# A change to a kernel

A Trainium2 kernel in raw Bass. Each change is traced through the code before it is run; then its result is given, and at the end why.

## The inputs

From the reference program:

~~~python
kernel_name = 'mk_decoder_postln_d1_seqx_r8_9d1c9c'
~~~

The reference program's inputs, by name, type and shape:

~~~text
x: float32 [4, 256, 512]
ctx_4096: float32 [4, 1601, 512]
mask_1x1xSxS2_ff0: float32 [1, 1, 256, 1601]
L0_attn_w_gate: float32 [1376, 512]
L0_attn_w_up: float32 [1376, 512]
L0_attn_w_down: float32 [512, 1376]
L0_xattn_Wq: float32 [4096, 512]
L0_xattn_Wk: float32 [1024, 512]
L0_xattn_Wv: float32 [1024, 512]
L0_xattn_Wo: float32 [512, 4096]
L0_xattn_q_norm_w: float32 [128]
L0_xattn_k_norm_w: float32 [128]
L0_ffn_route_w: float32 [8, 512]
L0_ffn_A: float32 [8, 16, 512]
L0_ffn_Bw: float32 [8, 512, 16]
~~~

## The kernel

This version passes the check below. Parts that the changes do not touch are left out, as marked.

~~~python
from contextlib import ExitStack
from dataclasses import dataclass
import concourse.bass as bass
from concourse import mybir
from concourse.alu_op_type import AluOpType as ALU
ACT = mybir.ActivationFunctionType
F32 = mybir.dt.float32
BF16 = mybir.dt.bfloat16
F32R = mybir.dt.float32r
U32 = mybir.dt.uint32
P = 128
B, S, D = 4, 256, 512
KV = 1601
I = 1376
H, G, HD = 32, 8, 128
E, R = 8, 16
T = B * S
TT = T // P
CT = D // P
# ... lines 20 to 24 left out
IP = (I + P - 1) // P * P
IC = (I + P - 1) // P
# ... lines 27 to 32 left out
AT_ABS = 5760
AT_R0 = 16768
AT_R1 = 28032
AT_C = 39296
AT_X = 43904
AT_S = 46976
AT_P = 49728
# ... lines 40 to 63 left out
    def wait(self, behind=0):
# ... lines 65 to 67 left out
class Chip:
    def __init__(self, nc, ctx):
# ... lines 70 to 72 left out
        self.raw = self.at("raw", [P, IC * D], AT_RAW)[:]
# ... lines 74 to 78 left out
    def at(self, name, shape, place, dt=F32):
        return self.nc.alloc_sbuf_tensor_at(name, shape, dt, offset=SBUF_START + 4 * place)
    def small(self, name, shape, dt=F32):
# ... lines 82 to 84 left out
        place = self.small_at
        self.small_at += (n + 7) // 8 * 8
        assert self.small_at <= AT_END
        return self.at(name, shape, place, dt)
# ... lines 89 to 100 left out
def gate_and_up(chip, abs_s, xT, WgT, WuT, pS, keys):
# ... lines 102 to 104 left out
    w_hi = [chip.at(f"w_hi{m}", [P, CT, IP], place, F32R) for m, place in enumerate((AT_R0, AT_R1))]
    w_lo = [chip.at(f"w_lo{m}", [P, CT, IP], place + CT * IP, F32R) for m, place in enumerate((AT_R0, AT_R1))]
    x_raw = chip.at("x_raw", [P, 2, CT, P], AT_X)
    x_hi = chip.at("x_hi", [P, 2, CT, P], AT_X + 2 * D, F32R)
    x_lo = chip.at("x_lo", [P, 2, CT, P], AT_X + 4 * D, F32R)
    s_sb = chip.at("s_sb", [P, 2, I], AT_S)
    p_sb = chip.at("p_sb", [P, 2, I], AT_P)
# ... lines 112 to 122 left out
    def sync(sp):
        def load_x(t, s):
            sp.dma_start(x_raw[:, s], cols(xT)[:, :, bass.ds(t * P, P)]).then_inc(x_in[s], 16)
        def store_p(t, s):
            sp.wait_ge(p_done, done(t))
            sp.dma_start(pS[t], p_sb[:, s]).then_inc(p_out[s], 16)
# ... lines 129 to 158 left out
    def scalar(act):
# ... lines 160 to 167 left out
        for n in range(2 * CT):
            act.wait_ge(w_in[n % RAW], 16 * (n // RAW + 1))
            act.copy(w_hi[n // CT][:, n % CT, 0:I], w_raw[:, n % RAW, :]).then_inc(w_hi_done, 1)
            if n == 0:
                split_x(0, 0, 0)
        silu(0, 0)
        split_x(1, 1, 0)
        silu(1, 1)
        with act.Fori(1, TT // 2) as i:
            for s in range(2):
                split_x(2 * i + s, s, i)
                silu(2 * i + s, s)
    def vector(dve):
        for n in range(2 * CT):
            dve.wait_ge(w_hi_done, n + 1)
            dve.tensor_tensor(w_lo[n // CT][:, n % CT, 0:I], w_raw[:, n % RAW, :],
                              w_hi[n // CT][:, n % CT, 0:I].bitcast(F32), ALU.subtract).then_inc(w_lo_done, 1)
        def absolute(t, s):
            dve.wait_ge(s_done, done(t))
            dve.tensor_scalar(abs_s[:, t, :].bitcast(U32), s_sb[:, s].bitcast(U32),
                              0x7FFFFFFF, None, ALU.bitwise_and).then_inc(abs_done, 1)
        def gate(t, s, i):
            dve.wait_ge(u_done, done(t))
            dve.wait_ge(p_out[s], landed(i - 1))
            dve.tensor_tensor(p_sb[:, s], u_ps, s_sb[:, s], ALU.mult).then_inc(p_done, 1)
        with dve.Fori(0, TT // 2 - 1) as i:
            for s in range(2):
                absolute(2 * i + s, s)
                gate(2 * i + s, s, i)
        absolute(TT - 2, 0)
        gate(TT - 2, 0, TT // 2 - 1)
        absolute(TT - 1, 1)
        keys.early["split_key_weights"](dve)
        gate(TT - 1, 1, TT // 2 - 1)
    def tensor(pe):
        with pe.Fori(0, TT // 2) as i:
            for s in range(2):
                t = 2 * i + s
                pe.wait_ge(x_lo_done, done(t))
                for m, free, ready in ((0, s_done, g_done), (1, p_done, u_done)):
                    pe.wait_ge(free, done(t - 1))
                    for c in range(CT):
                        pe.wait_ge(w_lo_done, CT * m + c + 1)
                        for b in range(GB):
                            w = slice(b * GW, min((b + 1) * GW, I))
                            last = product(pe, (g_ps, u_ps)[m][:, w], x_hi[:, s, c], x_lo[:, s, c],
                                           w_hi[m][:, c, w], w_lo[m][:, c, w], c == 0, c == CT - 1)
                    last.then_inc(ready, 1)
    def open_counts(eng, which):
        if which == "sync":
            begin_dma(eng, *x_in, *p_out)
        if which == "gpsimd":
            begin(eng, x_lo_done)
        if which == "scalar":
            begin(eng, x_hi_done, s_done)
        if which == "vector":
            begin(eng, p_done, abs_done)
        if which == "tensor":
            begin(eng, g_done, u_done)
    return Stage(sync, gpsimd, scalar, vector, tensor, {"open": open_counts})
def key_banks(chip, s):
    return chip.psum[:, 2 * s:2 * s + 2, :].rearrange("p b n -> p (b n)")
def transpose_keys(pe, chip, k_sb, first, s):
    banks = key_banks(chip, s % 3)
    pe.wait_ge(chip.sem("k_sb_done"), done(first + s))
    for g in range(G):
        last = pe.transpose(banks[:, g * P:(g + 1) * P], k_sb[:, g * HD:(g + 1) * HD], chip.ident)
    last.then_inc(chip.sem("kT_done"), 1)
def wait_keys_stored(eng, chip):
    for s in range(2):
        eng.wait_ge(chip.sem(f"v_out{s}"), landed((KT - 1 - s) // 2))
        eng.wait_ge(chip.sem(f"kT_out{s}"), landed((KT - 1 - s) // 2))
def keys_and_values(chip, abs_s, k_sb, WkT, WvT, ctxT, kS, vS, down):
    sem, psum = chip.sem, chip.psum
    N = G * HD
    NB = N // 512
    RING = 3
    STEPS = KT // RING - 1
    assert KT == RING * (STEPS + 1)
    CHUNKS = 2 * NB * CT
    SLOTS = IC - 1
# ... lines 249 to 265 stand in the diff
    var = chip.small("var", [P, RING, G])
    rstd = chip.small("rstd", [P, RING, G])
    bit = chip.small("bit", [P, TT], U32)
    cand = chip.small("cand", [P, TT], U32)
    less = chip.small("less", [P, TT])
    below = chip.small("below", [P, TT], U32)
    thr = chip.small("thr", [P, TT], U32)
    n_less = chip.small("n_less", [P, TT])
    need = chip.small("need", [P, TT])
    equal = flags[:, 0]
    w_in = [sem(f"kvw_in{s}") for s in range(SLOTS)]
    w_hi_done, w_lo_done = sem("kvw_hi_done"), sem("kvw_lo_done")
    c_in = [sem(f"c_in{s}") for s in range(RING)]
    c_hi_done, c_lo_done = sem("c_hi_done"), sem("c_lo_done")
    k_done, v_done, kT_done = sem("k_done"), sem("v_done"), sem("kT_done")
    ssq_done, var_done, rstd_done = sem("ssq_done"), sem("var_done"), sem("rstd_done")
    k_sb_done, v_sb_done, kT_sb_done = sem("k_sb_done"), sem("v_sb_done"), sem("kT_sb_done")
    v_half, v_half_sb = sem("v_half"), sem("v_half_sb")
    v_out = [sem(f"v_out{s}") for s in range(2)]
    kT_out = [sem(f"kT_out{s}") for s in range(2)]
    chain = sem("bit_chain")
    pool_passed, dve_passed, sp_passed = sem("pool_passed_k"), sem("dve_passed_k"), sem("sp_passed_k")
    def k_banks(s):
        return key_banks(chip, s)
    v_bank = NB * RING
    v_ps = psum[:, v_bank:v_bank + NB, :].rearrange("p b n -> p (b n)")
    BODY = 2 * RING
    TRIPS = STEPS // 2
    LAST = KT - 1
    def tiles(eng, step, trips=TRIPS, stop=KT):
        with eng.Fori(0, trips) as i:
            for s in range(BODY):
                step(i, s)
        for t in range(BODY * trips, stop):
            step(t // BODY, t % BODY)
    def fresh(i, s):
        t = BODY * i + s
        return (LAST_KEY, KT * P - NK) if isinstance(i, int) and t == LAST else (t * P, 0)
    def is_tile(i, s):
        return not isinstance(i, int) or BODY * i + s < KT
    def c_source(i, s):
        return first_c if isinstance(i, int) and BODY * i + s == 0 else c_raw[:, s % RING]
    def load_w(sp, n):
        j = n % (CHUNKS // 2) // CT
        sp.dma_start(w_raw[:, n % SLOTS], cols(sources[n // (CHUNKS // 2)])[:, n % CT, j * 512:(j + 1) * 512]
                     ).then_inc(w_in[n % SLOTS], 16)
    def load_c(sp, i, s):
        sp.wait_ge(c_lo_done, done(BODY * i + s - RING))
        sp.dma_start(c_raw[:, s % RING], cols(ctxT)[:, :, bass.ds(fresh(i, s)[0], P)]).then_inc(c_in[s % RING], 16)
    def first_loads(sp):
        sp.dma_start(first_c, cols(ctxT)[:, :, 0:P]).then_inc(c_in[0], 16)
        for n in range(SLOTS):
            load_w(sp, n)
    def loads(sp):
        for t in range(1, RING):
            load_c(sp, 0, t)
        for n in range(SLOTS, CHUNKS):
            sp.wait_ge(w_lo_done, n - SLOTS + 1)
            load_w(sp, n)
    def sync(sp):
        def store(i, s):
            t, r = BODY * i + s, s % 2
            start, old = fresh(i, s)
            at = bass.ds(start + old, P - old)
            sp.wait_ge(v_sb_done, done(t))
            sp.dma_start(vS[at, :], v_sb[old:P, r]).then_inc(v_out[r], 16)
            wait_apart(sp, kT_sb_done, done(t), sp_passed)
            sp.dma_start(kS[:, :, at].rearrange("g d k -> d g k"),
                         kT_sb[:, r].rearrange("d (g k) -> d g k", g=G)[:, :, old:P]).then_inc(kT_out[r], 16)
        def step(i, s):
            if is_tile(i, s + RING):
                load_c(sp, i, s + RING)
            store(i, s)
        sp.wait_ge(w_lo_done, CHUNKS)
        sp.wait_ge(c_lo_done, done(0))
        for s in range(2):
            sp.wait_ge(sem(f"p_out{s}"), landed(TT // 2 - 1))
        down.early["first_loads"](sp)
        tiles(sp, step, TRIPS - 1)
    def gpsimd(pool):
        def split_c(i, s):
            pool.wait_ge(c_hi_done, done(BODY * i + s))
            pool.tensor_tensor(c_lo[s % RING][:], c_source(i, s), c_hi[s % RING][:].bitcast(F32),
# ... lines 349 to 362 left out
    def scalar(act):
        def split_c(i, s):
            act.wait_ge(c_in[s % RING], landed(2 * i + s // RING))
            act.wait_ge(v_done, done(BODY * i + s - RING))
            act.copy(c_hi[s % RING][:], c_source(i, s)).then_inc(c_hi_done, 1)
        split_c(0, 0)
        for n in range(CHUNKS):
# ... lines 370 to 377 left out
            act.copy(w_hi[m][:, j, n % CT], w_raw[:, n % SLOTS]).then_inc(w_hi_done, 1)
        def squares(i, s):
# ... lines 380 to 382 left out
            for g in range(G):
                at = slice(g * HD, (g + 1) * HD)
                last = act.activation(square[:, at], k_banks(s % RING)[:, at], ACT.Square,
# ... lines 386 to 411 left out
        act.copy(v_sb[:, s % 2, 512:N], psum[:, v_bank + 1, :]).then_inc(v_sb_done, 1)
        down.early["split_w"](act, range(2, 5))
        turned(i, s)
    def split_weights(dve, chunks):
        for n in chunks:
            m, j = n // (CHUNKS // 2), n % (CHUNKS // 2) // CT
            dve.wait_ge(w_hi_done, n + 1)
            dve.tensor_tensor(w_lo[m][:, j, n % CT], w_raw[:, n % SLOTS], w_hi[m][:, j, n % CT].bitcast(F32),
# ... lines 420 to 466 left out
            for m in range(trip_tiles):
                norm_keys(2 * i + m // BODY, m % BODY)
                for q in range(trip_bits * TT * m // trip_tiles, trip_bits * TT * (m + 1) // trip_tiles):
                    find_bit(q)
            assert bits.n == per_trip
        bits.base, bits.n = first, per_trip * trips
        counts, parts = last_bits * TT, 4
        total, spread = counts + TT + parts * TT, last_tiles - 2
        for m in range(last_tiles - 1):
            norm_keys(2 * trips + m // BODY, m % BODY)
            for q in range(total * min(m, spread) // spread, total * min(m + 1, spread) // spread):
                if q < counts:
                    find_bit(q)
                elif q < counts + TT:
                    if q == counts:
                        bits.wait()
                    count(thr, q - counts, n_less)
                else:
                    if q == counts + TT:
                        bits.wait()
                        bits.done(dve.tensor_scalar(need[:], n_less[:], -1.0, float(DROP), ALU.mult, ALU.add))
                    choose((q - counts - TT) // parts, (q - counts - TT) % parts)
        bits.wait()
        down.early["gates"](dve, 0, 0)
        down.early["split_gates"](dve, 0, 0)
        down.early["split_w_rest"](dve, 0)
        norm_keys(LAST // BODY, LAST % BODY)
    def tensor(pe):
        def project(i, s, which, out, blocks=range(NB), first=False):
            for j in blocks:
                for c in range(CT):
                    if first:
                        pe.wait_ge(w_lo_done, CT * (NB * which + j) + c + 1)
                    last = product(pe, out[:, j * 512:(j + 1) * 512], c_hi[s % RING][:, c], c_lo[s % RING][:, c],
                                   w_hi[which][:, j, c], w_lo[which][:, j, c], c == 0, c == CT - 1)
            return last
        def keys(i, s, first=False):
            pe.wait_ge(c_lo_done, done(BODY * i + s))
            pe.wait_ge(kT_sb_done, done(BODY * i + s - RING))
            project(i, s, 0, k_banks(s % RING), range(NB), first).then_inc(k_done, 1)
        def values(i, s, first=False):
            pe.wait_ge(v_sb_done, done(BODY * i + s - 1))
            project(i, s, 1, v_ps, range(NB), first).then_inc(v_done, 1)
        def step(i, s):
            keys(i, s + 1)
            transpose_keys(pe, chip, k_sb, BODY * i, s)
            values(i, s + 1)
        pe.wait_ge(sem("s_done"), done(TT - 1))
        pe.wait_ge(sem("ident_done"), 3)
        keys(0, 0, True)
        values(0, 0, True)
        pe.wait_ge(sem("p_done"), done(TT - 1))
        tiles(pe, step, TRIPS, LAST - 1)
        i, s = LAST // BODY, LAST % BODY
        keys(i, s)
        transpose_keys(pe, chip, k_sb, BODY * i, s - 1)
        pe.wait_ge(v_sb_done, done(LAST - 1))
        project(i, s, 1, v_ps, range(1)).then_inc(v_half, 1)
        pe.wait_ge(kT_sb_done, done(LAST - 1))
        down.early["transpose_gates"](pe, 0, 0)
        project(i, s, 1, v_ps, range(1, NB)).then_inc(v_done, 1)
    def open_counts(eng, which):
        if which == "sync":
            begin_dma(eng, *c_in, *v_out, *kT_out)
        if which == "gpsimd":
            begin(eng, c_lo_done, var_done, rstd_done)
        if which == "scalar":
            begin(eng, c_hi_done, ssq_done, v_sb_done, kT_sb_done)
        if which == "vector":
            begin(eng, k_sb_done)
        if which == "tensor":
            begin(eng, k_done, v_done, kT_done)
    return Stage(sync, gpsimd, scalar, vector, tensor, {
        "open": open_counts, "first_loads": first_loads, "loads": loads,
        "split_key_weights": lambda dve: split_weights(dve, range(CHUNKS // 2))})
def down_and_norm(chip, keep, x1T_hi, x1T_lo, x, WdT, pS, x1S, k_sb, queries):
    sem, psum, ident = chip.sem, chip.psum, chip.ident
    w_raw = chip.raw.rearrange("p (c n) -> p c n", c=IC)
    w_hi = chip.at("wd_hi", [P, IC, D], AT_R0, F32R)
    w_lo = chip.at("wd_lo", [P, IC, D], AT_R0 + IC * D, F32R)
# ... lines 547 to 553 stand in the diff
    stats = chip.small("stats_d", [P, 2, 6])
    mv = chip.small("mv_d", [P, 2, 2])
    rstd = chip.small("rstd_d", [P, 2])
    w_in = sem("wd_in")
    p_in = [sem(f"pd_in{s}") for s in range(2)]
    x_in = [sem(f"xd_in{s}") for s in range(2)]
    w_hi_done, w_pads, p_pads = sem("wd_hi_done"), sem("w_pads"), sem("p_pads")
    w_even, w_odd = sem("wd_lo_even"), sem("wd_lo_odd")
    chain = sem("chain_d")
    h_done, hT_done = sem("h_done"), sem("hT_done")
    hT_hi_done, hT_lo_done = sem("hT_hi_done"), sem("hT_lo_done")
    down_done, mv_done, rstd_done = sem("down_done"), sem("mv_done"), sem("rstd_done_d")
    x1_done, x1T_done, x1T_hi_done, x1T_lo_done = (sem("x1_done"), sem("x1T_done"), sem("x1T_hi_done"),
                                                   sem("x1T_lo_done"))
    x1_out = [sem(f"x1_out{s}") for s in range(2)]
    dve_passed = sem("dve_passed_d")
    def hT_ps(s):
        return psum[:, 3 * s:3 * s + 3, :].rearrange("p b n -> p (b n)")[:, 0:GN]
    def y_ps(s):
        return psum[:, 6 + s, :]
    FIRST, LAST = 1, TT - 4
    def steps(eng, step):
        step(0, 0)
        with eng.Fori(0, (LAST - FIRST + 1) // 2) as i:
            for m in range(FIRST, FIRST + 2):
                step(i, m)
        for m in range(LAST + 1, TT):
            step(0, m)
    def is_tile(i, m):
        return not isinstance(i, int) or 0 <= 2 * i + m < TT
    def rows(n):
        return P if n < IC - 1 else IR
    def wait_w_lo(eng, n):
        eng.wait_ge(w_odd if n % 2 else w_even, n // 2 + 1)
    def wait_all_w_lo(eng):
        wait_w_lo(eng, IC - 2)
        wait_w_lo(eng, IC - 1)
    def load_p(sp, t, s):
        sp.dma_start(p_sb[:, s, 0:I], pS[t]).then_inc(p_in[s], 16)
    def load_x(sp, t, s):
        sp.dma_start(x_sb[:, s], x[bass.ds(t * P, P), :]).then_inc(x_in[s], 16)
    def first_loads(sp):
        full = (IC - 1) * P
        sp.dma_start(w_raw[:, 0:IC - 1], cols(WdT[0:full, :])).then_inc(w_in, 16)
        sp.dma_start(w_raw[0:IR, IC - 1], WdT[full:I, :]).then_inc(w_in, 16)
        for s in range(2):
            load_p(sp, s, s)
            load_x(sp, s, s)
    def sync(sp):
        def store(i, m):
            sp.wait_ge(x1_done, done(2 * i + m))
            sp.dma_start(x1S[bass.ds((2 * i + m) * P, P), :], x1_sb[:, m % 2]).then_inc(x1_out[m % 2], 16)
        def step(i, m):
            if isinstance(i, int) and m == LAST + 1:
                wait_all_w_lo(sp)
                queries.early["first_loads"](sp)
            if is_tile(i, m + 2):
                sp.wait_ge(hT_done, done(2 * i + m))
                load_p(sp, 2 * i + m + 2, m % 2)
            if is_tile(i, m - 1):
                store(i, m - 1)
                if is_tile(i, m + 1):
                    load_x(sp, 2 * i + m + 1, (m + 1) % 2)
        steps(sp, step)
        store(0, TT - 1)
    def pad(pool):
        pool.memset(p_sb[:, :, I:GN], 0.0).then_inc(p_pads, 1)
    def gpsimd(pool):
        def root(i, m):
            s = m % 2
            pool.wait_ge(mv_done, done(2 * i + m))
            pool.tensor_tensor(rstd[:, s:s + 1], mv[:, s, 1:2], chip.minus_half[:, 0:1], ALU.pow
                               ).then_inc(rstd_done, 1)
        pool.wait_ge(h_done, done(0))
        for n in range(1, IC, 2):
            pool.wait_ge(w_hi_done, n + 1)
            pool.tensor_tensor(w_lo[0:rows(n), n], w_raw[0:rows(n), n], w_hi[0:rows(n), n].bitcast(F32), ALU.subtract
                               ).then_inc(w_odd, 1)
        def step(i, m):
            if is_tile(i, m - 1):
# ... lines 634 to 636 left out
    def split_w(act, tiles):
        for n in tiles:
            if n == 0:
                act.wait_ge(w_in, 32)
            act.copy(w_hi[0:rows(n), n], w_raw[0:rows(n), n]).then_inc(w_hi_done, 1)
# ... lines 642 to 661 left out
    def gates(dve, i, m):
        dve.wait_ge(p_in[m % 2], landed(i + m // 2))
        dve.tensor_tensor(p_sb[:, m % 2, 0:I], p_sb[:, m % 2, 0:I], keep[:, 2 * i + m], ALU.mult
# ... lines 665 to 669 left out
    def split_w_rest(dve, n):
        dve.wait_ge(w_hi_done, n + 1)
        dve.tensor_tensor(w_lo[0:rows(n), n], w_raw[0:rows(n), n], w_hi[0:rows(n), n].bitcast(F32), ALU.subtract
                          ).then_inc(w_even, 1)
    def vector(dve):
# ... lines 675 to 698 left out
        dve.memset(w_hi[IR:P, IC - 1, :].bitcast(F32), 0.0).then_inc(w_pads, 1)
# ... lines 700 to 715 left out
        before, per_trip, trips = own.n, 6, (LAST - FIRST + 1) // 2
# ... lines 717 to 727 left out
    def transpose_gates(pe, i, m):
# ... lines 729 to 732 left out
        for c in range(IC):
            last = pe.transpose(hT_ps(m % 2)[:, c * P:(c + 1) * P], p_sb[:, m % 2, c * P:(c + 1) * P], ident)
        last.then_inc(hT_done, 1)
    def tensor(pe):
        def down(i, m, tiles):
            for c in tiles:
# ... lines 739 to 746 left out
                last = product(pe, y_ps(m % 2), hT_hi[m % 2][:, k], hT_lo[m % 2][:, k], w_hi[:, c], w_lo[:, c],
# ... lines 748 to 794 left out
def queries(chip, x1T_hi, x1T_lo, WqT, qn, kn, qS, attention):
    sem, psum, ident = chip.sem, chip.psum, chip.ident
    HG = H // G
    W = HG * HD
# ... lines 799 to 801 left out
    w_raw = chip.raw[:, 0:2 * CT * W].rearrange("p (r c n) -> p r c n", r=2, c=CT)
    SLOT = ((AT_S, AT_S + CT * W), (AT_R0, AT_R0 + CT * W))
    w_hi = [chip.at(f"wq_hi{r}", [P, CT, W], SLOT[r][0], F32R) for r in range(2)]
    w_lo = [chip.at(f"wq_lo{r}", [P, CT, W], SLOT[r][1], F32R) for r in range(2)]
    square = chip.at("square_q", [P, 2, W], AT_R0 + 2 * CT * W)
    q_sb = chip.at("q_sb", [P, 4, W], AT_R0 + 2 * CT * W + 2 * W)
    qT_sb = chip.at("qT_sb", [P, 4, W], AT_R0 + 2 * CT * W + 6 * W)
# ... lines 809 to 816 left out
    q_done, ssq_done, var_done, rstd_done = sem("q_done"), sem("ssq_q"), sem("var_done_q"), sem("rstd_done_q")
# ... lines 818 to 836 left out
    def load_w(sp, group, r):
        sp.dma_start(w_raw[:, r], cols(WqT)[:, :, bass.ds(group * W, W)]).then_inc(w_in[r], 16)
# ... lines 839 to 876 left out
    def split_hi(act, i, r, c):
        act.wait_ge(w_in[r], landed(i))
        act.wait_ge(q_done, done(BODY * i + TT * (r + 1) - 1 - BODY))
        act.copy(w_hi[r][:, c], w_raw[:, r, c]).then_inc(w_hi_done, 1)
    def squares(act, i, s):
# ... lines 882 to 884 left out
        for h in range(HG):
            last = act.activation(square[:, s % 2, h * HD:(h + 1) * HD], psum[:, bank(i, s), h * HD:(h + 1) * HD],
# ... lines 887 to 903 left out
    def split_lo(dve, i, r, c):
        dve.wait_ge(w_hi_done, done(CT * (2 * i + r) + c))
        dve.tensor_tensor(w_lo[r][:, c], w_raw[:, r, c], w_hi[r][:, c].bitcast(F32), ALU.subtract
# ... lines 907 to 920 left out
                              rstd[:, s % TT].unsqueeze(2).to_broadcast((P, HG, HD)), ALU.mult
                              ).then_inc(q_sb_done, 1)
        def turned(i, s):
            n = BODY * i + s
            dve.wait_ge(qT_done, done(n))
            dve.wait_ge(qT_out[s % 4], landed(BODY // 4 * i + s // 4 - 1))
            dve.tensor_scalar(qT_sb[:, s % 4], psum[:, bank(i, s)], w_qk[:, 0:1], None, ALU.mult
                              ).then_inc(qT_sb_done, 1)
        def step(i, s):
            if 1 <= s % TT <= CT and not last_group(i, s):
                split_lo(dve, i + s // TT, 1 - s // TT, s % TT - 1)
            norm(i, s)
            if last_trip(i):
                attention.early["vector"](dve, s - TT)
            turned(i, s)
        dve.wait_ge(w_qk_done, 1)
        steps(dve, step)
    def project(pe, i, s):
        i, s = (i + 1, s - BODY) if s >= BODY else (i, s)
        r, t = s // TT, s % TT
        pe.wait_ge(qT_sb_done, done(BODY * i + s - (4 if last_group(i, s) else TT)))
        for c in range(CT):
            if t == 0:
                pe.wait_ge(w_lo_done, done(CT * (2 * i + r) + c))
            at = slice(t * P, (t + 1) * P)
            last = product(pe, psum[:, bank(i, s)], x1T_hi[:, c, at], x1T_lo[:, c, at], w_hi[r][:, c], w_lo[r][:, c],
                           c == 0, c == CT - 1)
        last.then_inc(q_done, 1)
    def tensor(pe):
        def step(i, s):
            ahead = upcoming(i, s)
            if ahead is not None:
                project(pe, i, ahead)
            pe.wait_ge(q_sb_done, done(BODY * i + s))
            for h in range(HG):
                last = pe.transpose(psum[:, bank(i, s), h * P:(h + 1) * P], q_sb[:, s % 4, h * HD:(h + 1) * HD], ident)
            last.then_inc(qT_done, 1)
            if last_trip(i):
                attention.early["tensor"](pe, s - TT)
        project(pe, 0, 2)
        pe.wait_ge(sem("x1T_lo_done"), done(TT - 1))
        steps(pe, step)
    def open_counts(eng, which):
        if which == "sync":
            begin_dma(eng, *w_in, *qT_out)
        if which == "gpsimd":
            begin(eng, var_done, rstd_done)
        if which == "scalar":
            begin(eng, w_hi_done, ssq_done)
        if which == "vector":
            begin(eng, w_lo_done, q_sb_done, qT_sb_done)
        if which == "tensor":
            begin(eng, q_done, qT_done)
    return Stage(sync, gpsimd, scalar, vector, tensor, {
        "open": open_counts, "first_loads": first_loads, "norm_weights": norm_weights, "project": project,
        "split_first_hi": split_first_hi, "split_first_lo": split_first_lo, "squares": squares})
def attention(chip, mask, qS, kS, vS, oS, output):
    sem, psum, ident, raw = chip.sem, chip.psum, chip.ident, chip.raw
    ITEMS = B * G
    UNITS = 2 * ITEMS
    QT = 4
    QW = QT * P
    SB, SW = 4, 402
    KP = SB * SW
    PP = (KV + P - 1) // P * P
    NT = (KV + P - 1) // P
    KR = KV - (NT - 1) * P
    LAG = 3
    TB = 3
    RING = 4
    BODY = 4
    TRIPS = UNITS // BODY
    AT = {0: 1, 2: 2, 5: 3, 10: 0}
    INVERT_AT = {0: 0, 3: 1, 5: 2, 8: 3}
    BY_VECTOR = sorted((at + 1 + LAG) % NT for at in AT)
    BY_SCALAR = [kt for kt in range(NT) if kt not in BY_VECTOR]
    assert NT * BODY % RING == 0 and KP >= KV + KV % 2
    ends = [0, KP, KP + NT * HD, KP + NT * HD + 2 * QW]
    k_raw, v_raw, q_raw = (raw[:, a:b] for a, b in zip(ends, ends[1:]))
    minus_mask = chip.at("minus_mask", [P, S // P, KP], AT_ABS)
# ... lines 1001 to 1008 stand in the diff
    v_lo = pair("v_lo", (NT * HD,), 47104, AT_R1 + QT * PP)
    pT_hi = chip.at("pT_hi", [P, RING, QW], 36352, F32R)
    pT_lo = chip.at("pT_lo", [P, RING, QW], AT_R1 - RING * QW, F32R)
    o_sb = chip.at("o_sb", [P, 2, QW], 51456)
    t_min = chip.small("t_min", [P, 2 * QT])
    p_sum = chip.small("p_sum", [P, 2 * QT])
    p_inv = chip.small("p_inv", [P, 2 * QT])
    def t_bank(m):
        return psum[:, SB + m % (NT * BODY) % TB, :]
    mask_in, k_in, q_in, v_in = (sem(name) for name in ("mask_in", "k_in", "q_in", "v_in"))
    pads, mask_done = sem("pads_a"), sem("mask_done")
    kq_hi, kq_lo = sem("kq_hi"), sem("kq_lo")
    v_hi_done, v_lo_done = sem("v_hi_done"), sem("v_lo_done")
    s_done = sem("s_done_a")
    t_done, e_done, inv_done, p_done = sem("t_done"), sem("e_done"), sem("inv_done"), sem("p_done_a")
    pT_done, pT_lo_done = sem("pT_done"), sem("pT_lo_done")
    pT_hi_act, pT_hi_dve = sem("pT_hi_act"), sem("pT_hi_dve")
    pv_done = sem("pv_done")
    o_done = sem("o_done")
    o_out = [sem(f"o_out{s}") for s in range(2)]
    pool_passed, dve_passed = sem("pool_passed_a"), sem("dve_passed_a")
    o_ps = psum[:, SB + TB, :]
    def banked(ap):
        return ap.rearrange("p (b n) -> p b n", b=SB)
    def rows(kt):
        return P if kt < NT - 1 else KR
    def schedule(eng, position):
        with eng.Fori(0, TRIPS - 1) as i:
            for u in range(BODY):
                for kt in range(NT):
                    position(i, u, kt)
        for u in range(BODY):
            for kt in range(NT):
                position(TRIPS - 1, u, kt)
    def last_trip(i):
        return isinstance(i, int) and i == TRIPS - 1
    def exists(i, u):
        return u < BODY or not last_trip(i)
    def scored(u, kt):
        return (u + 1, AT[kt]) if AT[kt] else (u + 2, 0)
    def transposed(u, kt):
        return (u, kt + LAG) if kt + LAG < NT else (u + 1, kt + LAG - NT)
    def tile(i, u, j):
        return QT * (BODY * i + u) + j
    def key_step(i, u, kt):
        return NT * (BODY * i + u) + kt
    def share_step(i, u, kt, share):
        return len(share) * (BODY * i + u) + share.index(kt)
    def split(raw, hi, lo, at):
        return raw[at], [x[at] for x in hi], [x[at] for x in lo]
    def keys(blocks):
        return split(banked(k_raw), [x[:, :, 0:SW] for x in k_hi], [x[:, :, 0:SW] for x in k_lo], (slice(0, P), blocks))
    def columns(a, b):
        return slice(0, P), slice(a, b)
    KQ = [keys(slice(0, SB // 2)), keys(slice(SB // 2, SB)), split(q_raw, q_hi, q_lo, columns(0, 2 * QW))]
    V = [split(v_raw, v_hi, v_lo, columns(0, NT * HD // 2)), split(v_raw, v_hi, v_lo, columns(NT * HD // 2, NT * HD))]
    SPLIT_AT = {1: 0, 4: 1, 9: 2}
    def splits(i, u, kt, kq, v):
        if kt not in SPLIT_AT:
            return
        if u % 2 and not last_trip(i):
            kq(2 * i + u // 2 + 2, u // 2 % 2, SPLIT_AT[kt])
        if not u % 2 and SPLIT_AT[kt] < len(V) and not (last_trip(i) and u):
            v(2 * i + u // 2 + 1, (u // 2 + 1) % 2, SPLIT_AT[kt])
    def load_kq(sp, item):
        sp.dma_start(k_raw[:, 0:KV], kS[item % G, :, bass.ds(item // G * KV, KV)]).then_inc(k_in, 16)
        sp.dma_start(q_raw, qS[item]).then_inc(q_in, 16)
    def load_v(sp, item):
        sp.dma_start(v_raw[:, 0:(NT - 1) * HD].rearrange("p (t d) -> p t d", d=HD),
                     vS[bass.ds(item // G * KV, KV - KR), bass.ds(item % G * HD, HD)
                        ].rearrange("(t p) d -> p t d", p=P)).then_inc(v_in, 16)
    def load_last_v(sp, item):
        sp.dma_start(v_raw[0:KR, (NT - 1) * HD:NT * HD],
                     vS[bass.ds(item // G * KV + (KV - KR), KR), bass.ds(item % G * HD, HD)]
                     ).then_inc(v_in, 16)
    def first_loads(sp):
        load_kq(sp, 0)
        for r in range(S // P):
            sp.dma_start(minus_mask[:, r, 0:KV], mask[r * P:(r + 1) * P, :]).then_inc(mask_in, 16)
        load_v(sp, 0)
# ... lines 1089 to 1128 left out
    def normalize(pool, i, u, j):
        at = p_sb[u % 2][:, j, 0:KV]
# ... lines 1131 to 1174 left out
    def exp(act, i, u, j):
        n = QT * (u % 2) + j
        at = p_sb[u % 2][:, j, 0:KV]
        act.wait_ge(t_done, done(tile(i, u, j)))
        act.activation(at, at, ACT.Exp, bias=t_min[:, n:n + 1], scale=-1.0, accum_out=p_sum[:, n:n + 1]
                       ).then_inc(e_done, 1)
# ... lines 1181 to 1220 left out
    def subtract_mask(dve, i, u, j, spare=0):
        n = QT * (u % 2) + j
        wait_apart(dve, s_done, done(tile(i, u, j)), dve_passed)
        dve.tensor_tensor_reduce(banked(p_sb[u % 2][:, j, 0:KP]), psum[:, 0:SB, 0:SW],
# ... lines 1225 to 1263 left out
                invert(dve, i, u + 1, INVERT_AT[kt])
            if kt in AT and exists(i, scored(u, kt)[0]):
                subtract_mask(dve, i, *scored(u, kt))
            if exists(i, transposed(u, kt)[0]):
                split_p(i, *transposed(u, kt))
            if last_trip(i) and u >= BODY - 2:
                output.early["vector"](dve, u - BODY, kt)
        for kt in range(LAG):
            split_p(0, 0, kt)
        schedule(dve, position)
    def score(pe, i, u, j):
        slot, q = u // 2 % 2, slice(QW * (u % 2) + P * j, QW * (u % 2) + P * (j + 1))
        if j == 0 and u % 2 == 0:
            pe.wait_ge(kq_lo, done(len(KQ) * (2 * i + u // 2 + 1) - 1))
        pe.wait_ge(t_done, done(tile(i, u, j) - 1))
        for b in range(SB):
            last = product(pe, psum[:, b, 0:SW], q_hi[slot][:, q], q_lo[slot][:, q],
                           k_hi[slot][:, b, 0:SW], k_lo[slot][:, b, 0:SW], True, True)
        last.then_inc(s_done, 1)
    def early_tensor(pe, s):
        if s == 1:
            pe.wait_ge(sem("qT_sb_done"), done(TT * (G - 1) - 1))
        if 1 <= s < 5:
            score(pe, 0, 0, s - 1)
        if s == 6:
            score(pe, 0, 1, 0)
    def tensor(pe):
        def transpose_p(i, u, kt):
            m, n = NT * u + kt, key_step(i, u, kt)
            if kt == 0:
                pe.wait_ge(p_done, done(tile(i, u, QT - 1)))
            pe.wait_ge(pT_lo_done, done(n - 1 if m % (NT * BODY) == 0 else n - TB))
            for j in range(QT):
                last = pe.transpose(t_bank(m)[0:rows(kt), P * j:P * (j + 1)],
                                    p_sb[u % 2][:, j, P * kt:P * kt + rows(kt)], ident)
            last.then_inc(pT_done, 1)
        def weigh_values(i, u, kt):
            m, n, slot = NT * u + kt, key_step(i, u, kt), u // 2 % 2
            r, d = rows(kt), slice(HD * kt, HD * (kt + 1))
            if kt == 0:
                pe.wait_ge(v_lo_done, done(len(V) * (2 * i + u // 2 + 1) - 1))
                pe.wait_ge(o_done, done(BODY * i + u - 1))
            pe.wait_ge(pT_lo_done, done(n))
            product(pe, o_ps, v_hi[slot][0:r, d], v_lo[slot][0:r, d], pT_hi[0:r, m % RING], pT_lo[0:r, m % RING],
                    kt == 0, kt == NT - 1).then_inc(pv_done, 1)
        def position(i, u, kt):
            if kt in AT and exists(i, scored(u, kt)[0]):
                score(pe, i, *scored(u, kt))
            weigh_values(i, u, kt)
            if exists(i, transposed(u, kt)[0]):
                transpose_p(i, *transposed(u, kt))
        pe.wait_ge(sem("qT_sb_done"), done(TT * G - 1))
        for kt in range(LAG):
            transpose_p(0, 0, kt)
        schedule(pe, position)
    def open_counts(eng, which):
        if which == "sync":
            begin_dma(eng, k_in, q_in, v_in, *o_out)
        if which == "gpsimd":
            begin(eng, v_lo_done, p_done)
        if which == "scalar":
            begin(eng, kq_hi, v_hi_done, e_done, pT_hi_act, o_done)
        if which == "vector":
            begin(eng, kq_lo, t_done, inv_done, pT_hi_dve, pT_lo_done)
        if which == "tensor":
            begin(eng, s_done, pT_done, pv_done)
    return Stage(sync, gpsimd, scalar, vector, tensor, {
        "open": open_counts, "first_loads": first_loads, "last_v": last_v, "gpsimd": early_gpsimd,
        "scalar": early_scalar, "vector": early_vector, "tensor": early_tensor})
def wait_attention_stored(eng, chip):
    for s in range(2):
        eng.wait_ge(chip.sem(f"o_out{s}"), landed(B * H // 2 - 1))
def output_and_experts(chip, oS, x1S, WoT, AT, routeT, BwT, out):
    sem, psum, ident, raw = chip.sem, chip.psum, chip.ident, chip.raw
    QUADS = H // 4
    JOINT = 2 * QUADS
    STEPS = TT * QUADS
    WR, OR = 3, 4
    W = 4 * P
    RING = 3
# ... lines 1344 to 1354 stand in the diff
    wh_sb = chip.at("wh_sb", [P, 2, E * R], 18048 + 6 * D)
    whT_sb = chip.at("whT_sb", [P, 2, P], 18048 + 6 * D + 2 * P)
    expert_in = chip.at("expert_in", [P, CT, E * R + E], 37376)
    expert_out = chip.at("expert_out", [P, D], 38016)
    x1_sb = chip.at("x1_in", [P, 2, D], 47488)
    x2T_sb = chip.at("x2T_sb", [P, 2, D], 47488 + 2 * D)
    out_sb = chip.at("out_sb", [P, 2, D], 47488 + 4 * D)
    stats = chip.small("stats", [P, 2, TT, 6])
    mv = chip.small("mv", [P, 2, TT, 2])
    rstd = chip.small("rstd_f", [P, 2, TT])
    rank = chip.small("rank", [P, E])
    best = chip.small("best", [P, TT])
    ranked = chip.small("ranked", [P, TT, E])
    first = chip.small("first", [P, TT])
    route = chip.small("route", [P, TT, E])
    w_in = [sem(f"wo_in{s}") for s in range(WR)]
    o_in = [sem(f"o_in{s}") for s in range(OR)]
    x1_in, expert_loaded, consts = [sem(f"x1_in{s}") for s in range(2)], sem("expert_loaded"), sem("consts")
    w_hi_done, w_lo_done = sem("wo_hi_done"), sem("wo_lo_done")
    o_hi_done, o_lo_done = sem("o_hi_done"), sem("o_lo_done")
    step_done = sem("step_done")
    chain = sem("chain_f")
    mv_done = [sem(f"mv_done_f{k}") for k in range(2)]
    rstd_done = [sem(f"rstd_done_f{k}") for k in range(2)]
    x2_done = sem("x2_done")
    x2T_done, x2T_sb_done, h_done, wh_done = sem("x2T_done"), sem("x2T_sb_done"), sem("h_done_f"), sem("wh_done")
    whT_done, whT_sb_done, f_done = sem("whT_done"), sem("whT_sb_done"), sem("f_done")
    out_done, out_out = sem("out_done"), [sem(f"out_out{s}") for s in range(2)]
    SUM, NORM, TURN, LOGITS, TURN_BACK, EXPERT, END = range(7)
    def summed(t):
        return JOINT if t < 2 else JOINT + (t - 1) * QUADS
    def phase(n, t):
        return n - summed(t) - (2 if t == 1 else 0)
    def y_bank(t):
        return psum[:, t % 3, :]
    x2T_ps, h_ps, whT_ps, f_ps = (psum[:, 3 + k, :] for k in range(4))
    SLOTS = range(STEPS + END + 1)
    def tile(n):
        return (n % 2, n // 2) if n < JOINT else (n // QUADS, n % QUADS)
    def load_w(sp, n):
        sp.dma_start(w_raw[:, n % WR], cols(WoT)[:, 2 * n:2 * n + 2, :]).then_inc(w_in[n % WR], 16)
    def load_o(sp, n):
        t, c = tile(n)
        sp.dma_start(o_raw[:, n % OR], oS[t // 2 * QUADS + c, t % 2]).then_inc(o_in[n % OR], 16)
    def load_x1(sp, t):
        sp.dma_start(x1_sb[:, t % 2], x1S[t * P:(t + 1) * P, :]).then_inc(x1_in[t % 2], 16)
    def first_loads(sp):
        for n in range(WR):
            load_w(sp, n)
            load_o(sp, n)
        load_o(sp, WR)
    def sync(sp):
        for s in range(2):
            sp.wait_ge(sem(f"x1_out{s}"), landed(TT // 2 - 1))
        for n in SLOTS:
            if n == 2:
                sp.dma_start(expert_in[:, :, 0:E * R], cols(AT)).then_inc(expert_loaded, 16)
                sp.dma_start(expert_in[:, :, E * R:E * R + E], cols(routeT)).then_inc(expert_loaded, 16)
                sp.dma_start(expert_out[:], BwT).then_inc(expert_loaded, 16)
            if n + WR < JOINT:
                sp.wait_ge(w_lo_done, n + 1)
                load_w(sp, n + WR)
            if n + OR < STEPS:
                if tile(n + OR) == (TT - 2, 0):
                    wait_attention_stored(sp, chip)
                sp.wait_ge(o_lo_done, n + 1)
                load_o(sp, n + OR)
            for t in range(TT):
                if n == summed(t) - QUADS // 2:
                    if t >= 2:
                        sp.wait_ge(mv_done[0], t - 1)
                    load_x1(sp, t)
                if phase(n, t) == END:
                    sp.wait_ge(out_done, t + 1)
                    sp.dma_start(out[t * P:(t + 1) * P, :], out_sb[:, t % 2]).then_inc(out_out[t % 2], 16)
        for s in range(2):
            sp.wait_ge(out_out[s], 16 * (TT // 2))
    def gpsimd(pool):
        for e in range(E):
            pool.memset(rank[:, e:e + 1], float(E - e)).then_inc(consts, 1)
# ... lines 1435 to 1444 left out
    def split_hi(act, n):
        if n < JOINT:
            act.wait_ge(w_in[n % WR], 16 * (n // WR + 1))
            act.copy(w_hi[n // 2][:, n % 2 * 2:n % 2 * 2 + 2], w_raw[:, n % WR]).then_inc(w_hi_done, 1)
# ... lines 1449 to 1451 left out
        act.copy(o_hi[:, n % RING], o_raw[:, n % OR]).then_inc(o_hi_done, 1)
# ... lines 1453 to 1466 left out
    def split_lo(dve, n):
        if n < JOINT:
            at = slice(n % 2 * 2, n % 2 * 2 + 2)
            dve.wait_ge(w_hi_done, n + 1)
            dve.tensor_tensor(w_lo[n // 2][:, at], w_raw[:, n % WR], w_hi[n // 2][:, at].bitcast(F32), ALU.subtract
                              ).then_inc(w_lo_done, 1)
        dve.wait_ge(o_hi_done, n + 1)
        dve.tensor_tensor(o_lo[:, n % RING], o_raw[:, n % OR], o_hi[:, n % RING].bitcast(F32), ALU.subtract
# ... lines 1475 to 1529 left out
    def tensor(pe):
        def multiply(n):
# ... lines 1532 to 1536 left out
            for h in range(4):
# ... lines 1538 to 1540 left out
                last = product(pe, y_bank(t), o_hi[:, r, q], o_lo[:, r, q], w_hi[c][:, h], w_lo[c][:, h],
# ... lines 1542 to 1576 left out
def decoder_layer(nc, x, xT, ctxT, mask, WgT, WuT, WdT, WqT, WkT, WvT, WoT, qn, kn, routeT, AT, BwT, out):
# ... lines 1578 to 1580 left out
    x1S = nc.dram_tensor("x1", (T, D), F32).ap()
    qS = nc.dram_tensor("queries", (B, G, HD, H // G, S), F32).ap()
    oS = nc.dram_tensor("attended", (B * H // 4, S // P, HD, 4 * P), F32).ap()
    with ExitStack() as whole:
        chip = Chip(nc, whole)
        abs_s = chip.at("abs_s", [P, TT, I], AT_ABS)
        k_sb = chip.at("k_sb", [P, G * HD], AT_X + 2 * D)
        x1T_hi = chip.at("x1T_hi", [P, CT, T], AT_R1, F32R)
        x1T_lo = chip.at("x1T_lo", [P, CT, T], AT_R1 + CT * T, F32R)
# ... lines 1590 to 1648 left out
def kernel(x, ctx_4096, mask_1x1xSxS2_ff0, L0_attn_w_gate, L0_attn_w_up, L0_attn_w_down, L0_xattn_Wq, L0_xattn_Wk,
# ... lines 1650 to 1653 left out
    def transposed(a, rows):
        return np.ascontiguousarray(np.asarray(a).reshape(rows, -1).T)
    x = np.asarray(x).reshape(T, D)
    arrays = {
        "x": np.ascontiguousarray(x),
        "xT": transposed(x, T),
# ... lines 1660 to 1663 left out
        "WdT": transposed(L0_attn_w_down, D),
# ... lines 1665 to 1667 left out
        "WoT": transposed(L0_xattn_Wo, D),
# ... lines 1669 to 1672 left out
        "BwT": np.ascontiguousarray(np.asarray(L0_ffn_Bw).transpose(0, 2, 1).reshape(E * R, D)),
# ... lines 1674 to 1677 left out
    out = nc.dram_tensor("out", (T, D), F32, kind="ExternalOutput").ap()
    decoder_layer(nc, out=out, **args)
    r = run_bass_kernel_spmd(nc, [{name + "_in": a for name, a in arrays.items()}], core_ids=[0])
    return r.results[0]["out"].reshape(B, S, D)
~~~

## The check

Each version is built for the chip and then run in the instruction-level simulator with its race detector on. The run must end, and the outputs must be finite and agree with the reference within bounds. A version can fail by a data race, a semaphore race, a deadlock, NaN or inf, wrong values, a read of memory that it has not written, or a refusal by the build. The simulator fills memory that was never written with NaN and refuses most reads of bytes that still belong to an earlier tile.

## Change 1, to the kernel above

~~~diff
--- before.py
+++ after.py
@@ -249,17 +249,18 @@
     raw = chip.raw.rearrange("p (r n) -> p r n", r=IC)
     w_raw, first_c = raw[:, 0:SLOTS], raw[:, SLOTS].rearrange("p (c n) -> p c n", c=CT)
     sources = (WkT, WvT)
-    w_hi = [chip.at(f"kvw_hi{m}", [P, NB, CT, 512], place, F32R) for m, place in enumerate((AT_R0, AT_R1))]
+    W_AT = (AT_R0, AT_R1 + 64)
+    w_hi = [chip.at(f"kvw_hi{m}", [P, NB, CT, 512], place, F32R) for m, place in enumerate(W_AT)]
     w_lo = [chip.at(f"kvw_lo{m}", [P, NB, CT, 512], place + NB * CT * 512, F32R)
-            for m, place in enumerate((AT_R0, AT_R1))]
+            for m, place in enumerate(W_AT)]
     TAIL = 2 * NB * CT * 512
     flags = chip.at("flags", [P, 2, I], AT_R0 + TAIL, BF16)
     order = chip.at("order", [P, I], AT_R0 + TAIL + I)
     c_raw = chip.at("c_raw", [P, RING, CT, P], AT_C)
-    HI_AT, LO_AT = (5, 6, 3), (7, 8, 4)
-    c_hi = [chip.at(f"c_hi{s}", [P, CT, P], AT_C + 512 * HI_AT[s], F32R) for s in range(RING)]
-    c_lo = [chip.at(f"c_lo{s}", [P, CT, P], AT_C + 512 * LO_AT[s], F32R) for s in range(RING)]
-    square = chip.at("square", [P, N], AT_X)
+    SLOT_AT = (AT_C + 5 * 512 + 8, AT_C + 7 * 512 + 24, AT_C + 3 * 512)
+    c_hi = [chip.at(f"c_hi{s}", [P, CT, P], SLOT_AT[s], F32R) for s in range(RING)]
+    c_lo = [chip.at(f"c_lo{s}", [P, CT, P], SLOT_AT[s] + 512, F32R) for s in range(RING)]
+    square = chip.at("square", [P, N], AT_X + 4 * 512)
     v_sb = chip.at("v_sb", [P, 2, N], AT_S)
     kT_sb = chip.at("kT_sb", [P, 2, N], AT_P)
     ssq = chip.small("ssq", [P, RING, G])
@@ -547,7 +548,7 @@
     GN = IC * P
     hT_hi = [chip.at(f"hT_hi{s}", [P, GN], AT_C + GN * s, F32R) for s in range(2)]
     hT_lo = [chip.at(f"hT_lo{s}", [P, GN], AT_C + GN * (2 + s), F32R) for s in range(2)]
-    p_sb = chip.at("pd_sb", [P, 2, GN], AT_R1 + 2 * CT * T)
+    p_sb = chip.at("pd_sb", [P, 2, GN], AT_R1 + 2 * CT * T + P)
     x_sb = chip.at("xd_sb", [P, 2, D], AT_X + 2 * 1024)
     y_sb = chip.at("yd_sb", [P, 2, D], AT_SMALL - 2 * D)
     x1_sb = chip.at("x1_sb", [P, 2, D], AT_X + 1024)
@@ -1001,8 +1002,8 @@
     p_sb = [chip.at("p_even", [P, QT, PP], 9088), chip.at("p_odd", [P, QT, PP], AT_R1)]
     def pair(name, shape, *places):
         return [chip.at(f"{name}{s}", [P, *shape], place, F32R) for s, place in enumerate(places)]
-    k_hi = pair("k_hi", (SB, 512), AT_C, AT_R0)
-    k_lo = pair("k_lo", (SB, 512), AT_C + SB * 512, AT_R0 + SB * 512)
+    k_hi = pair("k_hi", (SB, 512), AT_C, AT_R0 - 40)
+    k_lo = pair("k_lo", (SB, 512), AT_C + SB * 512, AT_R0 - 40 + SB * 512)
     q_hi = pair("q_hi", (2 * QW,), AT_C + 2 * SB * 512, AT_R0 + 2 * SB * 512)
     q_lo = pair("q_lo", (2 * QW,), AT_C + 2 * SB * 512 + 2 * QW, 48768)
     v_hi = pair("v_hi", (NT * HD,), 45440, 49792)
@@ -1344,11 +1345,12 @@
     LEAD = RING - 1
     w_raw = raw[:, 0:WR * 2 * D].rearrange("p (r h n) -> p r h n", r=WR, h=2)
     o_raw = raw[:, WR * 2 * D:WR * 2 * D + OR * W].rearrange("p (r n) -> p r n", r=OR)
-    QUAD_AT = (AT_C, AT_C + 8 * D, AT_ABS, AT_ABS + 8 * D, AT_ABS + 16 * D, 25088, 25088 + 8 * D, 25088 + 16 * D)
+    QUAD_AT = (AT_C - 88, AT_C + 8 * D - 24, AT_ABS - 64, AT_ABS + 8 * D - 48, AT_ABS + 16 * D - 8,
+               24832 + 256 - 80, 25088 + 8 * D - 56, 25088 + 16 * D - 40)
     w_hi = [chip.at(f"wo_hi{c}", [P, 4, D], QUAD_AT[c], F32R) for c in range(QUADS)]
     w_lo = [chip.at(f"wo_lo{c}", [P, 4, D], QUAD_AT[c] + 4 * D, F32R) for c in range(QUADS)]
-    o_hi = chip.at("o_hi", [P, RING, W], 22016, F32R)
-    o_lo = chip.at("o_lo", [P, RING, W], 22016 + RING * W, F32R)
+    o_hi = chip.at("o_hi", [P, RING, W], 21888, F32R)
+    o_lo = chip.at("o_lo", [P, RING, W], 21888 + RING * W, F32R)
     y1_sb = chip.at("y1_sb", [P, 2, D], 18048)
     y2_sb = chip.at("y2_sb", [P, 2, D], 18048 + 2 * D)
     x2_sb = chip.at("x2_sb", [P, 2, D], 18048 + 4 * D)
~~~

### Trace

1. Hunks in order.
   - Keys: the value weights `kvw_hi1`/`kvw_lo1` move up 64 words. `c_hi`/`c_lo` move to `SLOT_AT`. `square` moves from `AT_X` to `AT_X + 4 * 512`.
   - Down: `pd_sb` moves up `P` = 128 words.
   - Attention: `k_hi1`/`k_lo1` move down 40 words.
   - Output: the eight `QUAD_AT` places shift down, and `o_hi`/`o_lo` start at 21888 instead of 22016.
   - No semaphore, shape, loop, dtype or PSUM bank changes.

2. Constants in 4-byte words: P=128, D=512, CT=4, T=1024, I=1376, IC=11, IP=1408, NB=2, N=1024. `AT_R0`=16768, `AT_R1`=28032, `AT_C`=39296, `AT_X`=43904, `AT_S`=46976. All shifts are whole fp32 words, so each start stays at a multiple of 4 bytes, as the Trainium skill's SBUF page asks of an fp32 operand.

3. Value weights: each of hi and lo is 2·4·512 = 4096 words. `kvw_hi1` takes 28096..32192 and `kvw_lo1` takes 32192..36288. Does `pd_sb` still clear them? It matters because `down.early["first_loads"](sp)` fills it during the keys stage. It now starts at 28032+8192+128 = 36352 and ends at 36352+2816 = 39168, below `AT_C`. The 64 words between 36288 and 36352 are free. Both weight tensors stay inside the old up-projection region 28032..39296. The ACT wait for that reuse lies in left-out lines 370 to 377, so nothing is claimed of it.

4. Context splits, as offsets from `AT_C`:
   - `c_raw` 0..1536
   - slot 2: hi 1536..2048, lo 2048..2560
   - slot 0: hi 2568..3080, lo 3080..3592
   - slot 1: hi 3608..4120, lo 4120..4632

   They are disjoint. But 4632 is past 4608, so `c_lo1` takes the first 24 words of `AT_X`.

5. Who else uses 43904..43928? The gate stage has `x_raw` there (AT_X..AT_X+1024, slot 0). Old `square` also began at `AT_X`, but it has moved away. `k_sb` begins at AT_X+1024. Pool writes `c_lo1` after `pool.wait_ge(c_hi_done, ...)`, and ACT's copy into `c_hi1` follows all of ACT's `split_x` calls in its program order. Whether pool reads slot 0 of `x_raw` just before is in left-out lines. No printed line makes this a fault.

6. `square` is now 45952..46976, that is AT_X+2048..AT_X+3072. In the gate stage this is exactly `x_lo` (`AT_X + 4 * D`). Can ACT overwrite `x_lo` before PE has read it? `squares` reads `k_banks`, filled by `keys(0, 0, True)`, which PE issues after every gate and up product. The Trainium skill's TensorE page states that matmuls start and complete in program order, so a result of `k_done` stands after the last read of `x_lo`. `k_sb` at AT_X+1024..2048 is disjoint from `square`. Against the earlier stage the move holds.

7. Against the next stage: which down buffers are filled while keys still run? The down hunk's context prints `x_sb = chip.at("xd_sb", [P, 2, D], AT_X + 2 * 1024)`, unchanged. That is 43904+2048 = 45952, with 2·512 = 1024 words, ending at 46976. This is byte for byte the new `square`. Before the change `square` took AT_X..AT_X+1024, apart from it.

8. When is `xd_sb` written? In the keys `sync`, SP waits `w_lo_done` ≥ CHUNKS, `c_lo_done` ≥ done(0) and `p_out[s]`, then calls `down.early["first_loads"](sp)`, before `tiles(sp, step, TRIPS - 1)`. `first_loads` in `down_and_norm` ends with
   `for s in range(2): load_p(sp, s, s); load_x(sp, s, s)`,
   and `load_x` is `sp.dma_start(x_sb[:, s], x[bass.ds(t * P, P), :]).then_inc(x_in[s], 16)`. So rows 0..255 of x land in 45952..46976 near the start of the keys stage.

9. When is `square` written? ACT issues `act.activation(square[:, at], k_banks(s % RING)[:, at], ACT.Square, ...)` for g = 0..7, covering columns 0..1024, once per key tile.
   - First tile: it can run around the time SP's waits are satisfied. None of SP's three waits names `ssq_done`, `k_done` or any ACT write of `square`.
   - Middle tile: it runs with the DMA possibly landed and nothing having consumed it. SP's `store` and `load_c` do not touch x.
   - Last tile: it runs still before the down stage consumes x.

   Could ACT be waiting on `x_in`? Its head wait is left out, but a wait for that load before the first square would not help, because the squares would then destroy loaded data that the down stage needs. Waiting on the other side, SP would have to hold the load until the last squares, and the printed `sync` does not.

10. Consequence: a DMA write and ACT writes of the same bytes, with no order between them, for at least the first key tiles. Even where the DMA lands first, later squares replace x tiles 0 and 1, which feed the residual, so values would be wrong as well. Does `load_x` get repeated for tiles 0 and 1? In down's `sync`, `load_x(sp, 2 * i + m + 1, ...)` starts at m=1, loading tile 2, so there is no refill.

11. Remaining places.
    - `k_hi1` 16728..18776 and `k_lo1` 18776..20824: `p_even` ends at 9088+6656 = 15744 and `q_hi1` starts at 20864, so both are clear.
    - Quads: 39208..43304 and 43368..47464 (`x1_in` at 47488); 5696..9792, 9808..13904 and 13944..18040 (`y1_sb` at 18048); 25008..29104, 29128..33224 and 33240..37336 (`expert_in` at 37376).
    - `o_hi`/`o_lo` 21888..24960, after `whT_sb` at 21632 and after `q_hi1`'s end at 21888. `o_raw` uses 5120 words of raw, so quad 2 at 5696 stays beyond it if `raw` starts at 128; the constant is not printed.

12. Ranking: the one clear fault is `square` over `xd_sb`. It is met in the keys stage on every schedule, since no wait orders the two writers, and the race detector sees it before any output is compared. On a chip, wrong values would be the later symptom. The forecast is a data race on 45952..46976 between SP's `load_x` DMA and ACT's squares.

Verdict before the run: it fails with a data race (chance of passing: 4 in 100).

### Result

The version failed with a data race.

~~~text
RaceCondition: Single-core race (core 0)
WRITE(xd_sb_132) without proper synchronization with prior op WRITE(square_151) which is Activation instruction #43, but this WRITE is only synchronized with Activation instructions through #42. The current op is SDMA packets on HWDGE queue of SP (qSPDynamicHW) engines 0,1,2,3,4,5,6,7,8,9,10,11,12,13,14,15 (#48 on engine 0).
Prior Instruction I-1950 : ACT Activation wait:S[ssq_done]>=R[Activation_tmp_1947] out=[dt.float32@square_151_set:[[1024, 128], [1, 128]], dt.float32@ssq_154_set:[[24, 128], [1, 1]]] in=[dt.float32@banks_set:[[4096, 128], [1, 128]], 0, 1, 0] func=ActivationFunctionType.Square 
Current Instruction I-302 :  SP DMACopy out=[dt.float32@xd_sb_132_set:[[1024, 128], [1, 512]]] in=[dt.float32@x_in_set:[[512, 128], [1, 512]]] queue=qSPDynamicHW mode=Copy oob_is_err=True cce_op=AluOpType.bypass single_packet=False ant_dge_precooked=True  update:S[xd_in0]+=16
~~~

## Trying a fix

Steps 7 to 10 found this: `xd_sb_132` (I-302, SP) and `square_151` (I-1950, ACT) share 45952..46976. Restoring `square` to `AT_X` also needs `c_lo1` out of its first 24 words; moving all context places down 24 keeps the new layout's gaps.

~~~diff
--- before.py
+++ after.py
@@ -257,9 +257,10 @@
     flags = chip.at("flags", [P, 2, I], AT_R0 + TAIL, BF16)
     order = chip.at("order", [P, I], AT_R0 + TAIL + I)
-    c_raw = chip.at("c_raw", [P, RING, CT, P], AT_C)
-    SLOT_AT = (AT_C + 5 * 512 + 8, AT_C + 7 * 512 + 24, AT_C + 3 * 512)
+    C_AT = AT_C - 24
+    c_raw = chip.at("c_raw", [P, RING, CT, P], C_AT)
+    SLOT_AT = (C_AT + 5 * 512 + 8, C_AT + 7 * 512 + 24, C_AT + 3 * 512)
     c_hi = [chip.at(f"c_hi{s}", [P, CT, P], SLOT_AT[s], F32R) for s in range(RING)]
     c_lo = [chip.at(f"c_lo{s}", [P, CT, P], SLOT_AT[s] + 512, F32R) for s in range(RING)]
-    square = chip.at("square", [P, N], AT_X + 4 * 512)
+    square = chip.at("square", [P, N], AT_X)
     v_sb = chip.at("v_sb", [P, 2, N], AT_S)
     kT_sb = chip.at("kT_sb", [P, 2, N], AT_P)
~~~

`square` takes 43904..44928, clear of `k_sb` and `xd_sb`; `c_lo1` ends exactly at 43904. `c_raw` starts at 39272, after `pd_sb` ends at 39168. Its first 24 words are old weight padding past column I, and their first load follows the `p_out` waits. `c_hi2` stays clear of `hT_hi0`. The remaining risk is a left-out wait or a second fault among the other moved places, which looks small. Chance of passing: 86 in 100.

The patched version passed the check.

The pass confirms that the moved context places and the returned `square` satisfy the check; the patched version was not run on a chip. The patch cures the overlap itself and adds no wait. It gives up the change's move of `square` and keeps the gaps between the context slots. No run tested the return of `square` without the 24-word shift, so the shift's necessity rests on arithmetic, and no further place shows as needing mending.

## Why change 1 failed

The rule comes from the code: two writers of one range need an order. Before the change none was needed here, because `square` at `AT_X` ended at 44928, below `xd_sb`, and `c_lo1` ended exactly at `AT_X`.

A chip would be harmed (not run): squares recur for each key tile over x tiles 0 and 1, which the printed `sync` of the down stage never reloads. The Trainium skill calls unsynchronised access by independent engines a real hazard.

The trace in hindsight. The forecast was right, by the true cause. Steps 7 to 9 decided it and hold: identical ranges, then SP's waits that name no square. Step 11 slips in two places without changing its outcome: 21632 is where `whT_sb` ends (it starts at 21376), and the 5120 words of raw are `w_raw` and `o_raw` together, `o_raw` alone taking 2048. Step 5 rested partly on left-out pool lines, and step 11 on an unprinted start of `raw`. The 24-word intrusion of `c_lo1` into `AT_X`, which step 5 found no printed line to fault, was not tested on its own, since the failing run stopped at the race on `xd_sb`; it would share bytes with `square` once that returned, which is why the repair shifts the slots. The patched version keeps the moved weights of step 3 and the moved quads and attention buffers of step 11, and the simulator accepts them together.

To carry over. When a scratch buffer is moved in a hand-placed memory map, compare its new range with buffers of the next stage that are loaded early, and look for waits, direct or through other engines, that put the load after the scratch's last use.
